# Second read of the input tokens moved from plain loads on the sync queue to row-indexed gathers issued by GpSimd, with the row table kept in SBUF

A Trainium2 kernel in raw Bass, reviewed for correctness before it was run.

## The reference

~~~python
import numpy as np
import jax
import jax.numpy as jnp
def _softmax(x, axis=-1):
    return jax.nn.softmax(x, axis=axis)
def _gelu(x):
    return jax.nn.gelu(x, approximate=True)
def _silu(x):
    return jax.nn.silu(x)
def _sigmoid(x):
    return jax.nn.sigmoid(x)
def _layernorm(x, axis=-1, eps=1e-05):
    m = jnp.mean(x, axis=axis, keepdims=True)
    v = jnp.var(x, axis=axis, keepdims=True)
    return (x - m) / jnp.sqrt(v + eps)
def _scatter_add(tgt, idx, src, axis=0):
    return tgt.at[idx].add(src)
def _segment_sum(src, seg, n):
    return jax.ops.segment_sum(src, seg, n)
kernel_name = 'mk_hybrid_d1_jaxref_r4_2a12a3'
def setup_inputs(seed: int=0):
    np.random.seed(seed)
    _w = jnp.asarray
    def _L0_attn_a_setup():
        import jax, jax.numpy as jnp
        import numpy as np
        B, T, HM = (2, 512, 256)
        HEADS = 16
        DK = HM // 2 // HEADS
        DV = HM // HEADS
        LOW_RANK = 16
        GATE_NORM = 16.0
        EPS = 1e-05
        def _ln(x, w, b):
            m = x.mean(-1, keepdims=True)
            v = ((x - m) ** 2).mean(-1, keepdims=True)
            return (x - m) * jax.lax.rsqrt(v + EPS) * w + b
        def _rms(x, w):
            return x * jax.lax.rsqrt((x * x).mean(-1, keepdims=True) + EPS) * w
        def _gla(q, k, v, gk):
            def step(S, inp):
                qt, kt, vt, gt = inp
                S = jnp.exp(gt)[..., None] * S + kt[..., None] * vt[..., None, :]
                return (S, jnp.einsum('bhk,bhkv->bhv', qt, S))
            xs = tuple((jnp.moveaxis(a, 1, 0) for a in (q, k, v, gk)))
            S0 = jnp.zeros((q.shape[0], q.shape[2], q.shape[3], v.shape[3]), q.dtype)
            _, o = jax.lax.scan(step, S0, xs)
            return jnp.moveaxis(o, 0, 1)
        key = jax.random.key(seed)
        ks = jax.random.split(key, 12)
        def p(k, shape, s=0.02):
            return jax.random.normal(k, shape, jnp.float32) * s
        return dict(x=jax.random.normal(ks[0], (B, T, HM), jnp.float32), ln_w=jnp.ones((HM,), jnp.float32), ln_b=jnp.zeros((HM,), jnp.float32), Wq=p(ks[1], (HM, HEADS * DK)), Wk=p(ks[2], (HM, HEADS * DK)), Wv=p(ks[3], (HM, HEADS * DV)), gk_w1=p(ks[4], (HM, LOW_RANK)), gk_w2=p(ks[5], (LOW_RANK, HEADS * DK)), gk_b2=jnp.zeros((HEADS * DK,), jnp.float32), Wg=p(ks[6], (HM, HEADS * DV)), rms_w=jnp.ones((DV,), jnp.float32), Wo=p(ks[7], (HEADS * DV, HM)), W1=p(ks[8], (HM, 2 * HM)), b1=jnp.zeros((2 * HM,), jnp.float32), W2=p(ks[9], (2 * HM, HM)), b2=jnp.zeros((HM,), jnp.float32))
    _L0_attn_a_in = _L0_attn_a_setup()
    def _L0_attn_b_setup():
        import jax, jax.numpy as jnp
        import numpy as np
        key = jax.random.key(seed)
        ks = jax.random.split(key, 6)
        B_, S, D, N = (8, 1024, 256, 16)
        return {'x': jax.random.normal(ks[0], (B_, S, D), dtype=jnp.float32), 'A': jax.random.normal(ks[1], (N, N), dtype=jnp.float32), 'B': jax.random.normal(ks[2], (D, N), dtype=jnp.float32), 'C': jax.random.normal(ks[3], (N, D), dtype=jnp.float32), 'W_out': jax.random.normal(ks[4], (D, D), dtype=jnp.float32) * 0.02, 'b_out': jax.random.normal(ks[5], (D,), dtype=jnp.float32) * 0.02}
    _L0_attn_b_in = _L0_attn_b_setup()
    def _L0_ffn_setup():
        import jax, jax.numpy as jnp
        import numpy as np
        K_TOP = 2
        key = jax.random.key(seed)
        k1, k2, k3 = jax.random.split(key, 3)
        B, S, H, E = (4, 512, 256, 8)
        hidden_states = jax.random.normal(k1, (B, S, H), dtype=jnp.float32)
        router_w = jax.random.normal(k2, (E, H), dtype=jnp.float32) * 0.02
        expert_weights = jax.random.normal(k3, (E, H, H), dtype=jnp.float32) * 0.02
        return {'hidden_states': hidden_states, 'router_w': router_w, 'expert_weights': expert_weights}
    _L0_ffn_in = _L0_ffn_setup()
    _d = {'L0_attn_a_x': _L0_attn_a_in['x'], 'L0_attn_a_ln_w': _L0_attn_a_in['ln_w'], 'L0_attn_a_ln_b': _L0_attn_a_in['ln_b'], 'L0_attn_a_Wq': _L0_attn_a_in['Wq'], 'L0_attn_a_Wk': _L0_attn_a_in['Wk'], 'L0_attn_a_Wv': _L0_attn_a_in['Wv'], 'L0_attn_a_gk_w1': _L0_attn_a_in['gk_w1'], 'L0_attn_a_gk_w2': _L0_attn_a_in['gk_w2'], 'L0_attn_a_gk_b2': _L0_attn_a_in['gk_b2'], 'L0_attn_a_Wg': _L0_attn_a_in['Wg'], 'L0_attn_a_rms_w': _L0_attn_a_in['rms_w'], 'L0_attn_a_Wo': _L0_attn_a_in['Wo'], 'L0_attn_a_W1': _L0_attn_a_in['W1'], 'L0_attn_a_b1': _L0_attn_a_in['b1'], 'L0_attn_a_W2': _L0_attn_a_in['W2'], 'L0_attn_a_b2': _L0_attn_a_in['b2'], 'L0_attn_b_A': _L0_attn_b_in['A'], 'L0_attn_b_B': _L0_attn_b_in['B'], 'L0_attn_b_C': _L0_attn_b_in['C'], 'L0_attn_b_W_out': _L0_attn_b_in['W_out'], 'L0_attn_b_b_out': _L0_attn_b_in['b_out'], 'L0_ffn_router_w': _L0_ffn_in['router_w'], 'L0_ffn_expert_weights': _L0_ffn_in['expert_weights']}
    _x0 = _d['L0_attn_a_x']
    _d['L0_attn_a_x'] = jax.random.normal(jax.random.fold_in(jax.random.key(seed), 1), (8, 1024, 256), dtype=_x0.dtype)
    del _x0
    return _d
def reference(L0_attn_a_x, L0_attn_a_ln_w, L0_attn_a_ln_b, L0_attn_a_Wq, L0_attn_a_Wk, L0_attn_a_Wv, L0_attn_a_gk_w1, L0_attn_a_gk_w2, L0_attn_a_gk_b2, L0_attn_a_Wg, L0_attn_a_rms_w, L0_attn_a_Wo, L0_attn_a_W1, L0_attn_a_b1, L0_attn_a_W2, L0_attn_a_b2, L0_attn_b_A, L0_attn_b_B, L0_attn_b_C, L0_attn_b_W_out, L0_attn_b_b_out, L0_ffn_router_w, L0_ffn_expert_weights):
    def _L0_attn_a_ref(x, ln_w, ln_b, Wq, Wk, Wv, gk_w1, gk_w2, gk_b2, Wg, rms_w, Wo, W1, b1, W2, b2):
        import jax, jax.numpy as jnp
        import numpy as np
        B, T, HM = (2, 512, 256)
        HEADS = 16
        DK = HM // 2 // HEADS
        DV = HM // HEADS
        LOW_RANK = 16
        GATE_NORM = 16.0
        EPS = 1e-05
        def _ln(x, w, b):
            m = x.mean(-1, keepdims=True)
            v = ((x - m) ** 2).mean(-1, keepdims=True)
            return (x - m) * jax.lax.rsqrt(v + EPS) * w + b
        def _rms(x, w):
            return x * jax.lax.rsqrt((x * x).mean(-1, keepdims=True) + EPS) * w
        def _gla(q, k, v, gk):
            def step(S, inp):
                qt, kt, vt, gt = inp
                S = jnp.exp(gt)[..., None] * S + kt[..., None] * vt[..., None, :]
                return (S, jnp.einsum('bhk,bhkv->bhv', qt, S))
            xs = tuple((jnp.moveaxis(a, 1, 0) for a in (q, k, v, gk)))
            S0 = jnp.zeros((q.shape[0], q.shape[2], q.shape[3], v.shape[3]), q.dtype)
            _, o = jax.lax.scan(step, S0, xs)
            return jnp.moveaxis(o, 0, 1)
        Bb, Tt, _ = x.shape
        h = _ln(x, ln_w, ln_b)
        q = (h @ Wq).reshape(Bb, Tt, HEADS, DK)
        k = (h @ Wk).reshape(Bb, Tt, HEADS, DK)
        v = (h @ Wv).reshape(Bb, Tt, HEADS, DV)
        gk = jax.nn.log_sigmoid(h @ gk_w1 @ gk_w2 + gk_b2) / GATE_NORM
        gk = gk.reshape(Bb, Tt, HEADS, DK)
        o = _gla(q * DK ** (-0.5), k, v, gk)
        g = (h @ Wg).reshape(Bb, Tt, HEADS, DV)
        o = _rms(o, rms_w) * (g * jax.nn.sigmoid(g))
        x = x + o.reshape(Bb, Tt, HEADS * DV) @ Wo
        h2 = _ln(x, ln_w, ln_b)
        return x + jax.nn.gelu(h2 @ W1 + b1, approximate=False) @ W2 + b2
    def _L0_attn_b_ref(x, A, B, C, W_out, b_out):
        import jax, jax.numpy as jnp
        import numpy as np
        xB = jnp.einsum('bsd,dn->sbn', x, B)
        h0 = jnp.zeros((x.shape[0], A.shape[0]), dtype=x.dtype)
        def step(h, xb_t):
            h = jnp.tanh(xb_t + h @ A.T)
            return (h, h)
        _, hs = jax.lax.scan(step, h0, xB)
        y = jnp.einsum('sbn,nd->bsd', hs, C)
        return y @ W_out.T + b_out
    def _L0_ffn_ref(hidden_states, router_w, expert_weights):
        import jax, jax.numpy as jnp
        import numpy as np
        K_TOP = 2
        B, S, H = hidden_states.shape
        x = hidden_states.reshape(-1, H)
        logits = x @ router_w.T
        probs = jax.nn.softmax(logits, axis=-1)
        topk_vals, topk_idx = jax.lax.top_k(probs, K_TOP)
        topk_w = topk_vals / (topk_vals.sum(-1, keepdims=True) + 1e-06)
        expert_out = jnp.einsum('nh,eho->eno', x, expert_weights)
        combined = jnp.take_along_axis(expert_out.transpose(1, 0, 2), topk_idx[:, :, None], axis=1)
        combined = combined.transpose(1, 0, 2)
        remap_bias = jnp.take_along_axis(probs, topk_idx, axis=1).T[:, :, None]
        weights = topk_w.T[:, :, None]
        out = ((combined + remap_bias) * weights).sum(axis=0)
        return out.reshape(B, S, H)
    x = L0_attn_a_x
    x = x + _L0_attn_a_ref(_layernorm(x, axis=-1), L0_attn_a_ln_w, L0_attn_a_ln_b, L0_attn_a_Wq, L0_attn_a_Wk, L0_attn_a_Wv, L0_attn_a_gk_w1, L0_attn_a_gk_w2, L0_attn_a_gk_b2, L0_attn_a_Wg, L0_attn_a_rms_w, L0_attn_a_Wo, L0_attn_a_W1, L0_attn_a_b1, L0_attn_a_W2, L0_attn_a_b2)
    x = x + _L0_ffn_ref(_layernorm(x, axis=-1), L0_ffn_router_w, L0_ffn_expert_weights)
    x = x + _L0_attn_b_ref(_layernorm(x, axis=-1), L0_attn_b_A, L0_attn_b_B, L0_attn_b_C, L0_attn_b_W_out, L0_attn_b_b_out)
    x = x + _L0_ffn_ref(_layernorm(x, axis=-1), L0_ffn_router_w, L0_ffn_expert_weights)
    return x
_drawn_inputs = setup_inputs
def setup_inputs(seed=0):
    import zlib
    import numpy as np
    out = dict(_drawn_inputs(seed))
    spreads = {'L0_attn_a_ln_w': (1.0, 0.2),
     'L0_attn_a_ln_b': (0.0, 0.303),
     'L0_attn_a_gk_b2': (0.0, 0.8),
     'L0_attn_a_rms_w': (1.0, 0.6),
     'L0_attn_a_b1': (0.0, 0.1),
     'L0_attn_a_b2': (0.0, 0.1)}
    factors = {'L0_attn_a_gk_w1': 8.0, 'L0_attn_a_gk_w2': 8.0, 'L0_attn_b_b_out': 4.831}
    for name, (base, spread) in spreads.items():
        noise = np.random.default_rng([zlib.crc32(name.encode()), seed]).standard_normal(out[name].shape)
        drawn = base * np.exp(spread * noise) if base else spread * noise
        out[name] = jnp.asarray(drawn.astype(out[name].dtype))
    for name, factor in factors.items():
        out[name] = (out[name] * factor).astype(out[name].dtype)
    return out
~~~

## The kernel before

This version passed the check below.

Parts that the change does not touch are left out, as marked.

~~~python
from contextlib import ExitStack
import concourse.bass as bass
import numpy as np
from concourse import mybir
F32 = mybir.dt.float32
F32R = mybir.dt.float32r
U32 = mybir.dt.uint32
ALU = mybir.AluOpType
ACT = mybir.ActivationFunctionType
AX = mybir.AxisListType
P = 128
B, T, D = 8, 1024, 256
TS = 32
ROUNDS = T // TS
TOK = B * TS
TILES = TOK // P
BQ = B // TILES
KC = D // P
HEADS, DK, DV = 16, 8, 16
HQ = 4
J = HEADS // HQ
RANK = 16
GATE_NORM = 16.0
FF = 512
FB = FF // P
E, TOPK = 8, 2
N = 16
NP = 128
NB = 3 * N
ROW_LEAD, ROW_REST = 64, 96
EPS = 1e-5
TOPK_EPS = 1e-6
QSCALE = float(DK) ** -0.5
MID = TS // 2 - 1
GMAX = 80.0 * GATE_NORM
PAIRS = E // 2
ROUTED = 32
GROUPS = TILES * PAIRS
VECTOR_GROUPS = TILES * (PAIRS - 1)
STAGES = 8
SKEW = STAGES - 1
PEELED = STAGES
BANK = {"Y0": 3, "Z": 2, "QK": 6, "VG0": 2, "VG1": 0, "KT": 6, "SD": 0, "O": 4, "OG": 7, "WO": 7, "Y1": 6, "F1A": 3,
# ... lines 44 to 46 left out
BANK_ORDER = {
# ... lines 48 to 63 left out
C_ID, C_CAUSAL, C_HEAD, C_BLOCK, C_IOTA, C_RESET = 0, 128, 160, 164, 228, 236
C_PART = C_RESET + TOK
C_END = C_PART + 3
def constants():
# ... lines 68 to 73 left out
    c[:, C_IOTA:C_IOTA + E] = np.arange(E)[None]
    c[:, C_RESET:C_RESET + TOK] = (np.arange(TOK)[None] % TS) != 0
    block = p // N
    c[:, C_PART] = block == 1
# ... lines 78 to 80 left out
def build(nc, x, wts, out):
    ctx = ExitStack()
    with ctx:
        def sb(name, shape, dt=F32):
            return ctx.enter_context(nc.sbuf_tensor(name, shape, dt))
        sems = {}
        def sem(name):
            if name not in sems:
                sems[name] = ctx.enter_context(nc.semaphore(name))
# ... lines 90 to 94 left out
        blockmask = cst[:, C_BLOCK:C_BLOCK + HQ * DV]
        iota = cst[:, C_IOTA:C_IOTA + E]
        reset = cst[:, C_RESET:C_RESET + TOK]
        keeps_rest, lead_sign, whole_sign = (cst[0:NB, C_PART + n:C_PART + n + 1] for n in range(3))
# ... lines 99 to 108 left out
        W_END = W_2 + FB * D
# ... lines 110 to 112 left out
        rw = sb("rw", [P, KC, ROUTED])
        def wcols(base, part, c, width, at, n):
            o = base + c * width + at
            return wa[:, part, o:o + n]
        xin = sb("xin", [P, TILES, D])
# ... lines 118 to 128 left out
        vrow = nc.dram_tensor("vrow", (B, TS, D), F32, kind="Internal").ap()
        arow = nc.dram_tensor("arow", (B, TS, HQ, J * TS), F32, kind="Internal").ap()
# ... lines 131 to 136 left out
        oTs = sb("oTs", [P, 2, KC, TOK], F32R)
        xag, xhat, res, xmid, y1 = (sb(n, [P, TILES, D]) for n in ("xag", "xhat", "res", "xmid", "y1"))
        st_f, mv_f, rf = sb("st_f", [P, TILES, 6]), sb("mv_f", [P, TILES, 2]), sb("rf", [P, 3, TILES])
        h2Ts = sb("h2Ts", [P, 2, KC, TOK], F32R)
        gT, gTs = sb("gT", [P, FB, TOK]), sb("gTs", [P, 2, FB, TOK], F32R)
        used = [0]
        def staged(shape):
            n = int(np.prod(shape))
            used[0] += n
            names = " ".join(f"x{k}" for k in range(len(shape)))
            return stage[:, used[0] - n:used[0]].rearrange(f"p ({names}) -> p {names}", **{f"x{k}": d for k, d in enumerate(shape)})
        class Mix:
            def __init__(self, s):
# ... lines 150 to 157 left out
                self.lg, self.mx = self.lm[:, :, 0:E], self.lm[:, :, E:E + 8]
                self.ix, self.ixf = sb(f"ix{s}", [P, TILES, 8], U32), sb(f"ixf{s}", [P, TILES, TOPK])
                self.sub, self.p = sb(f"sub{s}", [P, TILES, E + TOPK]), sb(f"p{s}", [P, TILES, E + TOPK])
                self.two, self.dens, self.invs = sb(f"two{s}", [P, TILES]), sb(f"dens{s}", [P, 2, TILES]), sb(f"invs{s}", [P, 2, TILES])
# ... lines 162 to 174 left out
        ps = ctx.enter_context(nc.psum_tensor("ps", [P, 8, 512], F32))
        SD = BANK["SD"]
# ... lines 177 to 179 left out
        def by_head(i):
            return vtok[:, i, :].rearrange("p (h j v) -> p j h v", j=J, h=HQ)
        def bt(ap):
            return ap.rearrange("p (b t) -> p b t", t=TS)
        def raw(base, n):
            return stage[:, base:base + n]
        gate_weights = [(w1T[:], wts["gk_w1T"]), (w2g[:], wts["gk_w2"])]
        early_sync = [(raw(W_Q, KC * P), wts["Wq"]), (raw(W_VG, KC * 2 * D), wts["Wvg"])]
        early_scalar = [(raw(W_K, KC * P), wts["Wk"]), (cst[:], wts["consts"]), (lnw[:], wts["ln_w"]), (lnb[:], wts["ln_b"]),
                        (b2g[:], wts["gk_b2"])]
        late_sync = [(raw(W_1, KC * FF), wts["W1"]), (rw[:, :, 0:E], wts["router_w"]), (b1[:], wts["b1"])]
        late_sync += [(cT[:, :, n * N:(n + 1) * N], wts["C"]) for n in range(3)]
        late_sync += [(bin_[:, :, n * N:(n + 1) * N], wts["Bin"]) for n in range(3)]
        late_scalar = [(rmsw[:], wts["rms_w"]), (raw(W_O, KC * D), wts["Wo"]), (raw(W_2, FB * D), wts["W2"]),
                       (woutT[:], wts["W_out"]), (b2[:], wts["b2"]), (bout[:], wts["b_out"])]
        LEAD = {w: n + 1 for n, w in enumerate(("gate", "early", "recurrence_out", "late", "experts0", "experts"))}
        REST = {w: n + 1 for n, w in enumerate(("gate", "early", "scaled_out", "late", "recurrence", "experts0", "experts"))}
        recurrence_weights = [(a_raw[m * N:(m + 1) * N, n * N:(n + 1) * N], wts["A"]) for m in range(3) for n in range(3)]
        X_FIRST = 16 * TILES * (BQ - 1)
        GATE, EARLY, LATE = (16 * len(w) for w in (gate_weights, early_sync + early_scalar, late_sync + late_scalar))
        A_LOADED = 16 * len(recurrence_weights)
        def live(it, stage):
            return not isinstance(it, int) or 0 <= it - stage < ROUNDS
        def filling(it):
            return isinstance(it, int) and it < 5
        def cnt(it, stage):
            n = it - stage + 1
            return min(max(n, 0), ROUNDS) if isinstance(it, int) else n
        def readers(it, use):
            found = {}
            for order in BANK_ORDER.values():
                uses = [u for u, _, _ in order]
                if use in uses:
                    k, at, back = uses.index(use), it, 0
                    while not isinstance(at, int) or at >= 0:
                        k, at, back = (k - 1, at, back) if k else (len(order) - 1, at - 1, back + 1)
                        _, stage_, reader = order[k]
                        if live(at, stage_):
                            name, count = done_by(reader, cnt(at, stage_))
                            age = (back + stage_, -reader[2] if isinstance(reader, tuple) else 0)
                            if name not in found or age < found[name][0]:
                                found[name] = age, count
                            break
            return [(name, count) for name, (_, count) in found.items()]
        def done_by(reader, n):
            if isinstance(reader, tuple):
                name, of_round, k = reader
                return name, (n - 1) * of_round + k
            return reader, n
        def past(count):
            return max(count, 0) if isinstance(count, int) else count
        def value(eng, count):
            return past(count) if isinstance(count, int) else eng.to_reg(count)
        def rounds(eng, body):
            for it in range(PEELED):
                body(it)
            with eng.Fori(PEELED, ROUNDS) as it:
                body(it)
            for it in range(ROUNDS, ROUNDS + SKEW):
                body(it)
        block = ctx.enter_context(nc.Block())
        def load_first(eng, dst, i, name):
            for q in range(BQ):
                eng.dma_start(dst[q * TS:(q + 1) * TS, i, :], x[i * BQ + q, 0:TS, :]).then_inc(sem(name), 16)
        @block.sync
        def _(sp):
            def load_x(dst, n, name):
                for i in range(TILES):
                    sp.dma_start(dst[:, i, :], x[i * BQ:(i + 1) * BQ, bass.ds(n * TS, TS), :]).then_inc(sem(name), 16)
            def store(n):
                for i in range(TILES):
                    sp.dma_start(out[i * BQ:(i + 1) * BQ, bass.ds(n * TS, TS), :], m2.acc[:, i, :]).then_inc(sem("stored"), 16)
            load_first(sp, xin, 0, "x_loaded")
            for dst, src in early_sync:
                sp.dma_start(dst, src).then_inc(sem("early"), 16)
            for i in range(TILES):
                load_first(sp, xag, i, "x_again")
            sp.wait_ge(sem("pads_zero"), 1)
            sp.wait_ge(sem("early"), EARLY)
            for dst, src in late_scalar + late_sync[:6]:
                sp.dma_start(dst, src).then_inc(sem("late"), 16)
            sp.wait_ge(sem("spread_zero"), 1)
            def spread_v():
                for h in range(HQ):
                    cols = slice(h * J * DV, (h + 1) * J * DV)
                    sp.dma_start(vx[h * TS:(h + 1) * TS, :, h, :], vrow[:, :, cols].rearrange("b s c -> s b c")).then_inc(sem("v_spread"), 16)
            def spread_scores():
                for h in range(HQ):
                    sp.dma_start(atx[h * TS:(h + 1) * TS], arow[:, :, h, :].rearrange("b s c -> s b c")).then_inc(sem("att_spread"), 16)
            def body(it):
                c0, c2, c7 = (cnt(it, k) for k in (0, 2, 7))
                if live(it, 2):
                    spread, last, written = value(sp, c2), value(sp, c2 - 1), value(sp, c2 * 16)
                    sp.wait_ge(sem("pads_zero"), 1)
                    sp.wait_ge(sem("O11"), last)
                    sp.wait_ge(sem("vt1"), spread)
                    sp.wait_ge(sem("vt0"), spread)
                    sp.dma_start(vrow.rearrange("(i q) s c -> (q s) i c", q=BQ), vtok[:]).then_inc(sem("v_out"), 16)
                    sp.wait_ge(sem("pads_zero"), 1)
                    sp.wait_ge(sem("v_out"), written)
                    spread_v()
                    masked, kept = value(sp, 2 * c2), value(sp, c2 * 16)
                    sp.wait_ge(sem("pads_zero"), 1)
                    sp.wait_ge(sem("att"), masked)
                    sp.dma_start(arow.rearrange("(i q) s h c -> (q s) i (h c)", q=BQ), att[:].rearrange("p i h c -> p i (h c)")).then_inc(sem("att_out"), 16)
                    sp.wait_ge(sem("pads_zero"), 1)
                    sp.wait_ge(sem("att_out"), kept)
                    spread_scores()
                if live(it, 0) and not (isinstance(it, int) and it == 0):
                    sp.wait_ge(sem("y0"), past(TILES * (c0 - 1)))
                    load_x(xin, it, "x_loaded")
                if isinstance(it, int) and it == 1:
                    for dst, src in late_sync[6:]:
                        sp.dma_start(dst, src).then_inc(sem("late"), 16)
                    for dst, src in recurrence_weights:
                        sp.dma_start(dst, src).then_inc(sem("a_loaded"), 16)
                if isinstance(it, int) and it == 2:
                    sp.wait_ge(sem("weights_rest"), REST["late"])
                    sp.dma_start(stage[:].rearrange("p (c e d) -> p c e d", c=KC, e=E), wts["experts"]).then_inc(sem("experts"), 16)
                if live(it, 2) and not (isinstance(it, int) and it == 2):
                    sp.wait_ge(sem("res"), past(c2 - 1))
                    load_x(xag, it - 2, "x_again")
                if live(it, 7):
                    sp.wait_ge(sem("acc2"), c7 * VECTOR_GROUPS * 2)
                    store(it - 7)
            rounds(sp, body)
            sp.wait_ge(sem("stored"), 16 * TILES * ROUNDS)
        @block.gpsimd
        def _(pool):
            g = nc.gpsimd
            g.memset(mhalf[:], -0.5)
            g.memset(one[:], 1.0)
            g.memset(bin_[:, :, NB:NP], 0.0)
            g.memset(aT[:].bitcast(F32), 0.0)
            g.memset(cw[:].bitcast(F32), 0.0)
            g.memset(rw[:], 0.0)
            g.memset(hs[0:ROW_LEAD].bitcast(F32), 0.0)
            g.memset(elast[:], 0.0).then_inc(sem("zeros"), 1)
            pool.wait_ge(sem("zeros"), 1)
            g.memset(hs[ROW_LEAD:P].bitcast(F32), 1.0).then_inc(sem("zeros"), 1)
            pool.wait_ge(sem("zeros"), 2)
            g.memset(state[:], 0.0).then_inc(sem("pads_zero"), 1)
            pool.wait_ge(sem("pads_zero"), 1)
            pool.wait_ge(sem("spread_zero"), 1)
            def rstd(mv, buf, name, count, shift=False):
                g.tensor_scalar(buf[:, 0, :], mv[:, :, 1], EPS, 1.0, ALU.add, ALU.mult).then_inc(sem(f"var_{name}"), 1)
                pool.wait_ge(sem(f"var_{name}"), count)
                g.tensor_tensor(buf[:, 1, :], buf[:, 0, :], mhalf[:, 0:TILES], ALU.pow).then_inc(sem(f"rstd_{name}"), 1)
                if shift:
                    pool.wait_ge(sem(f"rstd_{name}"), count)
                    g.tensor_tensor(buf[:, 0, :], buf[:, 1, :], mv[:, :, 0], ALU.mult).then_inc(sem(f"mr_{name}"), 1)
                    target = value(pool, count)
                    pool.wait_ge(sem("pads_zero"), 1)
                    pool.wait_ge(sem(f"mr_{name}"), target)
                    g.tensor_scalar(buf[:, 2, :], buf[:, 0, :], -1.0, 1.0, ALU.mult, ALU.mult).then_inc(sem(f"shift_{name}"), 1)
            def inner_rstd(count):
                STEPS = 4
                rstd(mv_a, ra, "a", count)
                pool.wait_ge(sem("rstd_a"), count)
                g.tensor_tensor(ra[:, 2, :], ra[:, 1, :], ra[:, 1, :], ALU.mult).then_inc(sem("inner_step"), 1)
                pool.wait_ge(sem("inner_step"), past((count - 1) * STEPS + 1))
                g.tensor_tensor(ra[:, 3, :], ra[:, 2, :], mv_a[:, :, 1], ALU.mult).then_inc(sem("inner_step"), 1)
                target = value(pool, (count - 1) * STEPS + 2)
                pool.wait_ge(sem("pads_zero"), 1)
                pool.wait_ge(sem("inner_step"), target)
                g.tensor_scalar(ra[:, 4, :], ra[:, 3, :], EPS, 1.0, ALU.add, ALU.mult).then_inc(sem("inner_step"), 1)
                pool.wait_ge(sem("inner_step"), past((count - 1) * STEPS + 3))
                g.tensor_tensor(ra[:, 5, :], ra[:, 4, :], mhalf[:, 0:TILES], ALU.pow).then_inc(sem("inner_step"), 1)
                pool.wait_ge(sem("inner_step"), past(count * STEPS))
                g.tensor_tensor(ra[:, 6, :], ra[:, 5, :], ra[:, 1, :], ALU.mult).then_inc(sem("rstd_inner"), 1)
            def start_acc(m, i, count):
                g.tensor_tensor(m.part[:, i, 0, :], m.part[:, i, 0, :], m.part[:, i, 1, :], ALU.add).then_inc(sem(f"part{m.s}"), 1)
                pool.wait_ge(sem(f"part{m.s}"), past((count - 1) * TILES + i + 1))
                g.tensor_tensor(m.acc[:, i, :], m.x[:, i, :], m.part[:, i, 0, :], ALU.add).then_inc(sem(f"acc_start{m.s}"), 1)
            def keep_norm(count):
                pool.wait_ge(sem("rstd_inner"), count)
                pool.wait_ge(sem("xhat"), past(TILES * (count - 1)))
                g.tensor_tensor(nrm[:, 1, :], ra[:, 1, :], one[:, 0:TILES], ALU.mult)
                g.tensor_tensor(nrm[:, 0, :], mv_a[:, :, 0], one[:, 0:TILES], ALU.mult).then_inc(sem("nrm"), 1)
            def gated(count):
                pool.wait_ge(sem("onorm"), count)
                g.tensor_tensor(og[:].rearrange("p i d -> p (i d)"), onorm[:].rearrange("p h v -> p (h v)"),
                                     sg[:].rearrange("p i d -> p (i d)"), ALU.mult).then_inc(sem("og"), 1)
            def body(it):
                c0, c1, c2, c3, c4, c5, c6, c7 = (cnt(it, k) for k in range(STAGES))
                if live(it, 3) and filling(it):
                    gated(c3)
                if live(it, 2):
                    keep_norm(c2)
                    pool.wait_ge(sem("emid"), c2)
                    pool.wait_ge(sem("elast"), past(c2 - 1))
                    pool.wait_ge(sem("smid"), past(c2 - 1))
                    g.tensor_tensor(dec[:], emid[:], elast[:], ALU.mult).then_inc(sem("dec"), 1)
                if live(it, 3) and not filling(it):
                    gated(c3)
                if live(it, 7):
                    pool.wait_ge(sem("scaled2"), c7 * 2 * TILES)
                    start_acc(m2, 1, c7)
# ... lines 378 to 382 left out
                if live(it, 1):
                    target = value(pool, c1)
                    pool.wait_ge(sem("pads_zero"), 1)
                    pool.wait_ge(sem("mv_a"), target)
                    inner_rstd(c1)
                if live(it, 6):
                    target = value(pool, c6)
                    pool.wait_ge(sem("pads_zero"), 1)
                    pool.wait_ge(sem("mv_m2"), target)
                    rstd(m2.mv, m2.r, "m2", c6, True)
                if live(it, 4):
                    target = value(pool, c4)
                    pool.wait_ge(sem("pads_zero"), 1)
                    pool.wait_ge(sem("mv_m1"), target)
                    rstd(m1.mv, m1.r, "m1", c4, True)
                if live(it, 3):
                    pool.wait_ge(sem("x1"), past(c3 - 1))
                    g.tensor_tensor(res[:], xag[:], b2[:].unsqueeze(1).broadcast_to([P, TILES, D]), ALU.add).then_inc(sem("res"), 1)
                if live(it, 2):
                    pool.wait_ge(sem("smid"), c2)
                    pool.wait_ge(sem("dstate"), c2)
                    g.tensor_tensor(state[:], smid[:], dstate[:], ALU.add).then_inc(sem("state"), 1)
                if live(it, 3) and filling(it):
                    pool.wait_ge(sem("mv_f"), c3)
                    rstd(mv_f, rf, "f", c3)
                if live(it, 3):
                    pool.wait_ge(sem("xmid"), c3)
                    pool.wait_ge(sem("res"), c3)
                    g.tensor_tensor(res[:], res[:], xmid[:], ALU.add).then_inc(sem("res_mid"), 1)
                if live(it, 2):
                    pool.wait_ge(sem("dec"), c2)
                    g.tensor_tensor(elast[:], eq[:, :, TS - 1], one[:, 0:1].broadcast_to([P, B]), ALU.mult).then_inc(sem("elast"), 1)
                if live(it, 3) and not filling(it):
                    target = value(pool, c3)
                    pool.wait_ge(sem("pads_zero"), 1)
                    pool.wait_ge(sem("mv_f"), target)
                    rstd(mv_f, rf, "f", c3)
                if live(it, 4):
                    pool.wait_ge(sem("scaled1"), past((c4 - 1) * 2 * TILES + 2))
                    start_acc(m1, 0, c4)
                if live(it, 2):
                    target = value(pool, c2)
                    pool.wait_ge(sem("pads_zero"), 1)
                    pool.wait_ge(sem("oss"), target)
                    g.tensor_scalar(omean[:], oss[:], 1.0 / DV, EPS, ALU.mult, ALU.add).then_inc(sem("omean"), 1)
                if live(it, 4):
                    pool.wait_ge(sem("scaled1"), c4 * 2 * TILES)
                    start_acc(m1, 1, c4)
                if live(it, 2):
                    pool.wait_ge(sem("omean"), c2)
                    g.tensor_tensor(orstd[:], omean[:], mhalf[:], ALU.pow).then_inc(sem("orstd"), 1)
                if live(it, 6):
                    pool.wait_ge(sem("scaled2"), past((c6 - 1) * 2 * TILES + 2))
                    pool.wait_ge(sem("stored"), past((c6 - 1) * 16 * TILES))
                    start_acc(m2, 0, c6)
                if live(it, 4):
                    target = value(pool, c4)
                    pool.wait_ge(sem("pads_zero"), 1)
                    pool.wait_ge(sem("mv_r"), target)
                    rstd(mv_r, rr, "r", c4, True)
            rounds(pool, body)
        @block.scalar
        def _(act):
            a = nc.scalar
            load_first(act, xin, 1, "x_loaded")
            for dst, src in gate_weights:
                act.dma_start(dst, src).then_inc(sem("gate"), 16)
# ... lines 450 to 455 left out
            a.activation(wa[:, 0, 0:W_O], raw(0, W_O), ACT.Copy).then_inc(sem("weights_lead"), 1)
            act.wait_ge(sem("pads_zero"), 1)
            def split_late():
                act.wait_ge(sem("weights_psum"), 2)
# ... lines 460 to 506 left out
            def body(it):
# ... lines 508 to 519 left out
                if live(it, 3):
# ... lines 521 to 524 left out
                    mask_queries(3).then_inc(sem("qx"), 1)
                    if isinstance(it, int) and it == 3:
                        split_late()
                if live(it, 6):
                    state_of(0, c6)
                    state_of(1, c6)
                if live(it, 4):
                    act.wait_ge(sem("OG"), c4)
                    a.activation(oTs[:, 0], by_chunk("OG"), ACT.Copy).then_inc(sem("oT_lead"), 1)
                    if isinstance(it, int) and it == 4:
                        split_experts(0)
                        split_experts(1)
# ... lines 537 to 706 left out
        def _(dve):
            v = nc.vector
            v.memset(vx[:], 0.0).then_inc(sem("spread_zero"), 1)
            dve.wait_ge(sem("spread_zero"), 1)
            dve.wait_ge(sem("pads_zero"), 1)
            def split_early():
                dve.wait_ge(sem("weights_lead"), LEAD["gate"])
# ... lines 714 to 722 left out
            def split_recurrence():
                dve.wait_ge(sem("weights_lead"), LEAD["recurrence_out"])
                dve.wait_ge(sem("a_loaded"), A_LOADED)
                v.tensor_scalar(a_signed, a_lead.bitcast(F32), lead_sign, None, ALU.mult).then_inc(sem("signed"), 1)
                v.tensor_scalar(cw_signed, cw_lead.bitcast(F32), lead_sign, None, ALU.mult).then_inc(sem("signed"), 1)
                dve.wait_ge(sem("signed"), 2)
                v.tensor_tensor(cw[ROW_REST:ROW_REST + 1, :], bout[ROW_REST:ROW_REST + 1, :], bout_lead.bitcast(F32), ALU.subtract)
                v.scalar_tensor_tensor(aT[0:NB, 0:NB], a_raw, whole_sign, a_signed, ALU.mult, ALU.add)
                v.scalar_tensor_tensor(cw[0:NB, :], ps[0:NB, BANK["RB"], 0:D], whole_sign, cw_signed, ALU.mult, ALU.add).then_inc(sem("weights_rest"), 1)
            def split_state(k, count):
                dve.wait_ge(sem("rnn_tanh"), past((count - 1) * TS + k + 1))
# ... lines 734 to 744 left out
            def moments(st, mv, name, count):
                target = value(dve, count)
                dve.wait_ge(sem("pads_zero"), 1)
                dve.wait_ge(sem(f"st_{name}"), target)
                for i in range(TILES):
                    ins = v.bn_aggr(mv[:, i, :], st[:, i, :])
# ... lines 751 to 753 left out
            def combine(m, k, half, bank, count):
# ... lines 755 to 759 left out
                v.scalar_tensor_tensor(m.acc[:, i, :], ps[:, bank, half * D:(half + 1) * D], m.coef[:, i, e:e + 1],
                                            m.acc[:, i, :], ALU.mult, ALU.add).then_inc(sem(f"acc{m.s}"), 1)
            WEIGH = 8
            def top_two(m, bank, count):
                pieces = ps[:, bank, TOK:2 * TOK].rearrange("p (i s w) -> p i s w", i=TILES, w=ROUTED)[:, :, :, 0:E]
                v.tensor_reduce(m.lg, pieces.rearrange("p i s e -> p i e s"), AX.X, ALU.add).then_inc(sem(f"lg{m.s}"), 1)
                target = value(dve, count)
                dve.wait_ge(sem("pads_zero"), 1)
                dve.wait_ge(sem(f"lg{m.s}"), target)
                for i in range(TILES):
                    ins = v.max(m.mx[:, i, :], m.lg[:, i, :])
                ins.then_inc(sem(f"mx{m.s}"), 1)
            def below_top(m, count):
                target = value(dve, count)
                dve.wait_ge(sem("pads_zero"), 1)
                dve.wait_ge(sem(f"mx{m.s}"), target)
                for i in range(TILES):
                    ins = v.max_index(m.ix[:, i, :], m.mx[:, i, :], m.lg[:, i, :])
                v.tensor_tensor(m.sub[:], m.lm[:, :, 0:E + TOPK], m.mx[:, :, 0:1].broadcast_to([P, TILES, E + TOPK]),
                                     ALU.subtract).then_inc(sem(f"sub{m.s}"), 1)
            def denominators(m, count):
                v.tensor_copy(m.ixf[:], m.ix[:, :, 0:TOPK]).then_inc(sem(f"weigh{m.s}"), 1)
                v.tensor_reduce(m.dens[:, 0, :], m.p[:, :, 0:E], AX.X, ALU.add)
                v.tensor_tensor(m.two[:], m.p[:, :, E], m.p[:, :, E + 1], ALU.add).then_inc(sem(f"weigh{m.s}"), 1)
                dve.wait_ge(sem(f"weigh{m.s}"), past((count - 1) * WEIGH + 1))
                slots = [P, TOPK, TILES, E]
                v.tensor_tensor(m.oh[:], iota.unsqueeze(1).unsqueeze(1).broadcast_to(slots),
                                     m.ixf[:].rearrange("p i k -> p k i").unsqueeze(3).broadcast_to(slots), ALU.is_equal).then_inc(sem(f"weigh{m.s}"), 1)
                dve.wait_ge(sem(f"weigh{m.s}"), past((count - 1) * WEIGH + 2))
                v.scalar_tensor_tensor(m.dens[:, 1, :], m.dens[:, 0, :], TOPK_EPS, m.two[:], ALU.mult, ALU.add).then_inc(sem(f"weigh{m.s}"), 1)
                dve.wait_ge(sem(f"weigh{m.s}"), past((count - 1) * WEIGH + 4))
                v.reciprocal(m.invs[:], m.dens[:]).then_inc(sem(f"weigh{m.s}"), 1)
            def weights(m, count):
# ... lines 793 to 802 left out
                dve.wait_ge(sem(f"weigh{m.s}"), past((count - 1) * WEIGH + 8))
                v.tensor_reduce(m.bias[:], m.pw[:], AX.X, ALU.add).then_inc(sem(f"coef{m.s}"), 1)
            def mask_scores(j):
                return v.tensor_tensor(att[:].rearrange("p i h (j t) -> p j (i h) t", j=J)[:, j:j + 2],
# ... lines 807 to 810 left out
            def body(it):
# ... lines 812 to 841 left out
                if live(it, 1):
                    dve.wait_ge(sem("x_loaded"), c1 * 16 * TILES + X_FIRST)
                    dve.wait_ge(sem("nrm"), past(c1 - 1))
                    stats(xin, st_a, "a")
# ... lines 846 to 860 left out
                if live(it, 2):
                    dve.wait_ge(sem("vt1"), c2)
                    dve.wait_ge(sem("og"), past(c2 - 1))
                    v.scalar_tensor_tensor(sg[:, 1, :], th[:, 1, :], 1.0, ps[:, BANK["VG1"], D:2 * D], ALU.add, ALU.mult).then_inc(sem("sg1"), 1)
                    if isinstance(it, int) and it == 2:
                        scale_out()
# ... lines 867 to 881 left out
                if live(it, 2):
                    dve.wait_ge(sem("vt0"), c2)
                    v.scalar_tensor_tensor(sg[:, 0, :], th[:, 0, :], 1.0, ps[:, BANK["VG0"], D:2 * D], ALU.add, ALU.mult).then_inc(sem("sg0"), 1)
                if live(it, 6):
                    dve.wait_ge(sem("RO"), c6)
                    dve.wait_ge(sem("x2b"), c6)
                    v.tensor_tensor(m2.x[:].rearrange("p i d -> p (i d)"), ps[:, BANK["RO"], :], x2b[:].rearrange("p i d -> p (i d)"), ALU.add).then_inc(sem("x3"), 1)
                if live(it, 5):
                    split_state(0, c5)
# ... lines 891 to 902 left out
                if live(it, 4):
                    dve.wait_ge(sem("F2"), c4)
                    dve.wait_ge(sem("res_mid"), c4)
                    v.tensor_tensor(m1.x[:].rearrange("p i d -> p (i d)"), ps[:, BANK["F2"], :], res[:].rearrange("p i d -> p (i d)"), ALU.add).then_inc(sem("x1"), 1)
                if live(it, 5):
                    split_state(2, c5)
# ... lines 909 to 925 left out
                if live(it, 2):
# ... lines 927 to 929 left out
                    dve.wait_ge(sem("state"), past(c2 - 1))
                    v.tensor_tensor(dstate[:].rearrange("p (i q) c -> p i q c", q=BQ),
                                         ps[:, SD:SD + BQ, TOK:TOK + TILES * HQ * DV].rearrange("p q (i c) -> p i q c", i=TILES),
                                         blockmask.unsqueeze(1).unsqueeze(1).broadcast_to([P, TILES, BQ, HQ * DV]),
                                         ALU.mult).then_inc(sem("dstate"), 1)
                    if isinstance(it, int) and it == 2:
                        split_late()
                        split_recurrence()
                if live(it, 5):
                    split_state(6, c5)
                if live(it, 1):
                    normed(y0, xin, mv_a[:, :, 0], ra[:, 6, :], 1).then_inc(sem("y0"), 1)
                    if isinstance(it, int) and it == 1:
                        split_early()
                if live(it, 3):
                    dve.wait_ge(sem("WO"), c3)
                    dve.wait_ge(sem("res_mid"), past(c3 - 1))
                    v.tensor_tensor(xmid[:].rearrange("p i d -> p (i d)"), ps[:, BANK["WO"], :], xhat[:].rearrange("p i d -> p (i d)"), ALU.add).then_inc(sem("xmid"), 1)
                if live(it, 5):
                    split_state(7, c5)
# ... lines 950 to 971 left out
                if live(it, 1):
                    dve.wait_ge(sem("hT0"), c1)
                    rest(hTs, by_chunk("Y0"), "hTs")
                    if isinstance(it, int) and it == 3:
                        split_experts(0)
                if live(it, 4):
# ... lines 978 to 988 left out
                    weights(m1, c4)
                if live(it, 5):
                    split_state(12, c5)
                if live(it, 6):
                    dve.wait_ge(sem("lead2"), c6)
                    rest(m2.yT, by_chunk("T2"), "yT2")
                if live(it, 5):
                    split_state(13, c5)
                    split_state(14, c5)
                if live(it, 4):
                    dve.wait_ge(sem("acc_start1"), past((c4 - 1) * TILES + 1))
                    dve.wait_ge(sem("moe1"), past((c4 - 1) * GROUPS + 2))
                    combine(m1, 1, 0, BANK["G1_1"], c4)
                    combine(m1, 1, 1, BANK["G1_1"], c4)
                if live(it, 5):
                    split_state(15, c5)
                if live(it, 2):
                    dve.wait_ge(sem("nrm"), c2)
                    dve.wait_ge(sem("x_again"), c2 * 16 * TILES + X_FIRST)
                    normed(xhat, xag, nrm[:, 0, :], nrm[:, 1, :], 0).then_inc(sem("xhat"), 1)
                if live(it, 3):
                    dve.wait_ge(sem("h2T0"), c3)
                    rest(h2Ts, by_chunk("Y1"), "h2Ts")
                if live(it, 4):
                    dve.wait_ge(sem("moe1"), past((c4 - 1) * GROUPS + 3))
                    combine(m1, 2, 0, BANK["G1_2"], c4)
                if live(it, 5):
                    split_state(16, c5)
                if live(it, 4):
                    combine(m1, 2, 1, BANK["G1_2"], c4)
                if live(it, 6):
                    dve.wait_ge(sem("L2"), c6)
                    top_two(m2, BANK["L2"], c6)
                if live(it, 5):
                    split_state(17, c5)
                if live(it, 6):
                    below_top(m2, c6)
                if live(it, 2):
                    dve.wait_ge(sem("osq"), c2)
                    v.tensor_reduce(oss[:], osq[:], AX.X, ALU.add).then_inc(sem("oss"), 1)
                    if isinstance(it, int) and it == 3:
                        split_experts(1)
                if live(it, 5):
# ... lines 1032 to 1048 left out
                if live(it, 1):
                    dve.wait_ge(sem("glog"), c1)
                    dve.wait_ge(sem("emid"), past(c1 - 1))
                    v.tensor_tensor_scan(gcum[:], reset, glog[:], 0.0, ALU.mult, ALU.add).then_inc(sem("gcum"), 1)
                if live(it, 4):
                    combine(m1, 5, 1, BANK["G1_5"], c4)
                if live(it, 5):
                    split_state(20, c5)
                if live(it, 2):
                    normed(xhat, xag, nrm[:, 0, :], nrm[:, 1, :], 1).then_inc(sem("xhat"), 1)
                if live(it, 4):
                    dve.wait_ge(sem("moe1"), past((c4 - 1) * GROUPS + 7))
# ... lines 1061 to 1083 left out
        def _(pe):
# ... lines 1085 to 1088 left out
            ins.then_inc(sem("weights_psum"), 1)
            pe.wait_ge(sem("pads_zero"), 1)
            pe.wait_ge(sem("early"), EARLY)
            def recurrence_out():
# ... lines 1093 to 1163 left out
            def body(it):
# ... lines 1165 to 1292 left out
                if live(it, 2):
                    pe.wait_ge(sem("pads_zero"), 1)
                    pe.wait_ge(sem("qx"), masked)
                    pe.wait_ge(sem("smid"), held)
# ... lines 1297 to 1321 left out
                if live(it, 2):
                    target = value(pe, c2)
                    pe.wait_ge(sem("pads_zero"), 1)
                    pe.wait_ge(sem("ktok"), target)
                    state_update(0)
                    state_update(1).then_inc(sem("DS1"), 1)
# ... lines 1328 to 1458 left out
def kernel(**inputs):
# ... lines 1460 to 1483 left out
    drams = {k[3:]: nc.dram_tensor(k, v.shape, _mybir.dt.from_np(v.dtype), kind="ExternalInput").ap() for k, v in arrays.items()}
    out = nc.dram_tensor("out", (B, T, D), _mybir.dt.float32, kind="ExternalOutput").ap()
# ... lines 1486 to 1490 left out
~~~

## The change

The second copy of each round's tokens, `xag`, is now fetched by GpSimd with two indirect DMAs per round instead of by plain loads on the sync queue. A small U32 table `row` holds the flat row number of `x` for every partition and tile. It is built once with `iota` and moved on by `TS` rows after each round's gathers have landed. This frees the sync queue of the second load and removes its wait on `res`; the `x_again` counts are rebased to 32 per round.

~~~diff
--- before.py
+++ after.py
@@ -195,8 +195,10 @@
         LEAD = {w: n + 1 for n, w in enumerate(("gate", "early", "recurrence_out", "late", "experts0", "experts"))}
         REST = {w: n + 1 for n, w in enumerate(("gate", "early", "scaled_out", "late", "recurrence", "experts0", "experts"))}
         recurrence_weights = [(a_raw[m * N:(m + 1) * N, n * N:(n + 1) * N], wts["A"]) for m in range(3) for n in range(3)]
         X_FIRST = 16 * TILES * (BQ - 1)
+        rows_x = x.rearrange("b t d -> (b t) d")
+        row = sb("row", [P, 2, TILES], U32)
         GATE, EARLY, LATE = (16 * len(w) for w in (gate_weights, early_sync + early_scalar, late_sync + late_scalar))
         A_LOADED = 16 * len(recurrence_weights)
         def live(it, stage):
             return not isinstance(it, int) or 0 <= it - stage < ROUNDS
@@ -251,10 +253,8 @@
                     sp.dma_start(out[i * BQ:(i + 1) * BQ, bass.ds(n * TS, TS), :], m2.acc[:, i, :]).then_inc(sem("stored"), 16)
             load_first(sp, xin, 0, "x_loaded")
             for dst, src in early_sync:
                 sp.dma_start(dst, src).then_inc(sem("early"), 16)
-            for i in range(TILES):
-                load_first(sp, xag, i, "x_again")
             sp.wait_ge(sem("pads_zero"), 1)
             sp.wait_ge(sem("early"), EARLY)
             for dst, src in late_scalar + late_sync[:6]:
                 sp.dma_start(dst, src).then_inc(sem("late"), 16)
@@ -295,11 +295,8 @@
                         sp.dma_start(dst, src).then_inc(sem("a_loaded"), 16)
                 if isinstance(it, int) and it == 2:
                     sp.wait_ge(sem("weights_rest"), REST["late"])
                     sp.dma_start(stage[:].rearrange("p (c e d) -> p c e d", c=KC, e=E), wts["experts"]).then_inc(sem("experts"), 16)
-                if live(it, 2) and not (isinstance(it, int) and it == 2):
-                    sp.wait_ge(sem("res"), past(c2 - 1))
-                    load_x(xag, it - 2, "x_again")
                 if live(it, 7):
                     sp.wait_ge(sem("acc2"), c7 * VECTOR_GROUPS * 2)
                     store(it - 7)
             rounds(sp, body)
@@ -320,8 +317,11 @@
             pool.wait_ge(sem("zeros"), 2)
             g.memset(state[:], 0.0).then_inc(sem("pads_zero"), 1)
             pool.wait_ge(sem("pads_zero"), 1)
             pool.wait_ge(sem("spread_zero"), 1)
+            for q in range(BQ):
+                g.iota(row[q * TS:(q + 1) * TS, 0, :], [[BQ * T, TILES]], base=q * T, channel_multiplier=1)
+            g.iota(row[:, 1, :], [[0, TILES]], base=TS, channel_multiplier=0).then_inc(sem("row"), 1)
             def rstd(mv, buf, name, count, shift=False):
                 g.tensor_scalar(buf[:, 0, :], mv[:, :, 1], EPS, 1.0, ALU.add, ALU.mult).then_inc(sem(f"var_{name}"), 1)
                 pool.wait_ge(sem(f"var_{name}"), count)
                 g.tensor_tensor(buf[:, 1, :], buf[:, 0, :], mhalf[:, 0:TILES], ALU.pow).then_inc(sem(f"rstd_{name}"), 1)
@@ -355,8 +355,20 @@
                 pool.wait_ge(sem("rstd_inner"), count)
                 pool.wait_ge(sem("xhat"), past(TILES * (count - 1)))
                 g.tensor_tensor(nrm[:, 1, :], ra[:, 1, :], one[:, 0:TILES], ALU.mult)
                 g.tensor_tensor(nrm[:, 0, :], mv_a[:, :, 0], one[:, 0:TILES], ALU.mult).then_inc(sem("nrm"), 1)
+            def read_again(count):
+                target = value(pool, past(count - 1))
+                pool.wait_ge(sem("pads_zero"), 1)
+                pool.wait_ge(sem("res"), target)
+                pool.wait_ge(sem("row"), count)
+                for i in range(TILES):
+                    g.indirect_dma_start(xag[:, i, :], None, rows_x, bass.IndirectOffsetOnAxis(ap=row[:, 0, i:i + 1], axis=0)).then_inc(sem("x_again"), 16)
+            def next_rows(count):
+                target = value(pool, count * 16 * TILES)
+                pool.wait_ge(sem("pads_zero"), 1)
+                pool.wait_ge(sem("x_again"), target)
+                g.tensor_tensor(row[:, 0], row[:, 0], row[:, 1], ALU.add).then_inc(sem("row"), 1)
             def gated(count):
                 pool.wait_ge(sem("onorm"), count)
                 g.tensor_tensor(og[:].rearrange("p i d -> p (i d)"), onorm[:].rearrange("p h v -> p (h v)"),
                                      sg[:].rearrange("p i d -> p (i d)"), ALU.mult).then_inc(sem("og"), 1)
@@ -398,8 +410,10 @@
                 if live(it, 3):
                     pool.wait_ge(sem("x1"), past(c3 - 1))
                     g.tensor_tensor(res[:], xag[:], b2[:].unsqueeze(1).broadcast_to([P, TILES, D]), ALU.add).then_inc(sem("res"), 1)
                 if live(it, 2):
+                    read_again(c2)
+                if live(it, 2):
                     pool.wait_ge(sem("smid"), c2)
                     pool.wait_ge(sem("dstate"), c2)
                     g.tensor_tensor(state[:], smid[:], dstate[:], ALU.add).then_inc(sem("state"), 1)
                 if live(it, 3) and filling(it):
@@ -416,8 +430,10 @@
                     target = value(pool, c3)
                     pool.wait_ge(sem("pads_zero"), 1)
                     pool.wait_ge(sem("mv_f"), target)
                     rstd(mv_f, rf, "f", c3)
+                if live(it, 2):
+                    next_rows(c2)
                 if live(it, 4):
                     pool.wait_ge(sem("scaled1"), past((c4 - 1) * 2 * TILES + 2))
                     start_acc(m1, 0, c4)
                 if live(it, 2):
@@ -1003,9 +1019,9 @@
                 if live(it, 5):
                     split_state(15, c5)
                 if live(it, 2):
                     dve.wait_ge(sem("nrm"), c2)
-                    dve.wait_ge(sem("x_again"), c2 * 16 * TILES + X_FIRST)
+                    dve.wait_ge(sem("x_again"), c2 * 16 * TILES)
                     normed(xhat, xag, nrm[:, 0, :], nrm[:, 1, :], 0).then_inc(sem("xhat"), 1)
                 if live(it, 3):
                     dve.wait_ge(sem("h2T0"), c3)
                     rest(h2Ts, by_chunk("Y1"), "h2Ts")
~~~

## The check

The check is the build for the chip, then a run in the instruction-level simulator with its race detector on. The run must end, and the outputs must be finite and agree with the reference within bounds. The ways it can end:

A. it passes
B. a data race: two accesses to the same memory (SBUF, PSUM or DRAM) that nothing orders, a PSUM bank conflict among them
C. a semaphore race: a wait that different increments can meet, or an increment or clear that is not ordered with a wait and can change what the wait sees
D. deadlock or hang: instructions wait on each other for ever, whether the build finds the cycle, the simulator stops, or the run times out
E. NaN or inf turns up in an output or on the way
F. wrong values: finite, but they differ from the reference by more than the check allows
G. a read of memory that was never written or still holds another tile's data, or an access out of bounds
H. the build refuses the kernel: no space, an operand or instruction that the hardware rules do not allow, or a check of the builder such as low-precision accumulation
I. the chip stops the program with an error

## The review, before the run

**Row numbers.** Partition `p = q*TS + t` of tile `i` holds batch `i*BQ + q`, so its flat row is `(i*4+q)*1024 + 32n + t`.
- The four iotas use `base=q*T`, step `BQ*T` = 4096 over `TILES`, and `channel_multiplier=1`. This gives `q*1024 + t + 4096*i`, correct for n = 0 if the channel is counted from the slice's first partition.
- If the channel were the absolute partition, quadrant q would read 32q rows too far.
- No line of the kernel settles this, as it has no earlier `iota` instruction. Splitting by `q` with these bases is what a relative count needs.
- All of `row[:, 0]` and `row[:, 1]` is written before use.

**Advance.** `next_rows` adds 32 once per round, so `read_again(c2)` uses `32*(c2-1)`. The last gather's largest row is 7*1024 + 31*32 + 31 = 8191, inside the 8192 rows. The 32nd advance is never used. The Trainium skill's GPSIMD Engine Reference calls an all-32-bit-integer add on this engine exact, and the values are small anyway.

**`row` hazards.**
- The last iota raises `row` to 1, and each `next_rows(count)` raises it to count+1. `read_again(count)` waits `sem("row")` >= count, so the gather reads finished indices.
- Only the fifth iota increments. The kernel already relies on one increment closing a run of Pool writes, in the opening memsets and in `keep_norm`.
- The add in place waits `x_again` >= 32*count first, so no gather still reads the table.

**`x_again` counts.** There are two DMAs of 16 per round, so 32*c2, and DVE waits `c2 * 16 * TILES`. The `X_FIRST` term of 96 belonged to the eight opening loads, which are gone, so dropping it is right. Round count+1 is issued only after the Pool has seen 32*count, so increments of two rounds never mix. The wait covers both tiles, and the second `normed` follows on the same engine.

**Reuse of `xag`.** It has two visible readers.
- DVE's `normed` for the previous round is ordered by `keep_norm`'s wait on `xhat` >= 2*(count-1), earlier in the same Pool trip.
- The Pool's `res` add is ordered by `sem("res")` >= c2-1, which equals c3. That add is issued just above `read_again` in the same trip.
- The `res` add reads data that the previous trip's `next_rows` has already waited for.

**Boundaries.** Stage 2 is live for it = 2..33, giving c2 = 1..32. At it = 2 the `res` target is 0, and waits of 0 already occur, as for `elast`. In the loop, `value` takes a register and `row` takes an expression, and both forms are already in use.

**Deadlock.** DVE's `x_again` wait now depends on the Pool reaching `read_again`.
- Before that point the Pool waits on, among others, `mv_a`, `mv_m2`, `mv_m1` and `x1`. `x1` stands earlier in the DVE body than the `xhat` step. The moments are in left-out lines, but the `lead2` wait and `weights(m1, c4)`, both ahead of the `xhat` step, need the norms computed from `mv_m2` and `mv_m1`.
- `y0` already made DVE depend on the Pool passing `scaled2` and `inner_rstd`.
- `next_rows` waits only on a DMA that is already issued. `acc_start1` comes later on the Pool but needs nothing past that DMA.
- No cycle shows.

**Build.** The argument order is out, out offset, source, source offset. Each index AP is [128, 1] and each destination [128, 256]. `rows_x` is the whole contiguous input, so axis 0 strides 256 elements. The skill's DMA: Bandwidth & Descriptors page assigns indirect copies to GpSimd. The table adds 16 bytes per partition and one semaphore. U32 as the iota and index dtype is plausible but has no precedent in the visible code.

**Least trusted:** the `iota` lines, for the channel origin on a partition slice and for the dtype.

A 0.76, B 0.03, C 0.02, D 0.03, E 0.01, F 0.06, G 0.02, H 0.06, I 0.01.

Forecast: A.

## The result

The version failed with a data race.

~~~text
RaceCondition: Serialization hazard (Pool instruction with Q7 core 0 writing SBUF partitions 32-47 then Pool instruction with Q7 core 2 writing SBUF partitions 32-47): the earlier instruction is Pool instruction #17 and engine Pool is only synchronized with Pool instructions through #14 when the current instruction issues; two Q7 cores both reading, or both writing, the same 16 SBUF partitions at the same time can corrupt data and hang the Pool engine (seen on trn2 hardware). Make the Pool engine wait for the earlier instruction's completion before it issues the current one.
Earlier instruction:
I-381 :  PL Iota out=[dt.uint32@row_set+128:[[4, 32], [1, 2]]] pattern=[[4096, 2]] base=1024 channel_multiplier=1 
Current instruction:
I-384 :  PL Iota out=[dt.uint32@row_set+2:[[4, 128], [1, 2]]] pattern=[[0, 2]] base=32 channel_multiplier=0  update:S[row]++1
~~~

## The repair

A later version passed the same check. Against the failing version:

~~~diff
--- before.py
+++ after.py
@@ -313,19 +313,21 @@
             g.memset(hs[0:ROW_LEAD].bitcast(F32), 0.0)
             g.memset(elast[:], 0.0).then_inc(sem("zeros"), 1)
             pool.wait_ge(sem("zeros"), 1)
             g.memset(hs[ROW_LEAD:P].bitcast(F32), 1.0).then_inc(sem("zeros"), 1)
             pool.wait_ge(sem("zeros"), 2)
             g.memset(state[:], 0.0).then_inc(sem("pads_zero"), 1)
             pool.wait_ge(sem("pads_zero"), 1)
             pool.wait_ge(sem("spread_zero"), 1)
             for q in range(BQ):
-                g.iota(row[q * TS:(q + 1) * TS, 0, :], [[BQ * T, TILES]], base=q * T, channel_multiplier=1)
+                ins = g.iota(row[q * TS:(q + 1) * TS, 0, :], [[BQ * T, TILES]], base=q * T, channel_multiplier=1)
+            ins.then_inc(sem("rows_first"), 1)
+            pool.wait_ge(sem("rows_first"), 1)
             g.iota(row[:, 1, :], [[0, TILES]], base=TS, channel_multiplier=0).then_inc(sem("row"), 1)
             def rstd(mv, buf, name, count, shift=False):
                 g.tensor_scalar(buf[:, 0, :], mv[:, :, 1], EPS, 1.0, ALU.add, ALU.mult).then_inc(sem(f"var_{name}"), 1)
                 pool.wait_ge(sem(f"var_{name}"), count)
                 g.tensor_tensor(buf[:, 1, :], buf[:, 0, :], mhalf[:, 0:TILES], ALU.pow).then_inc(sem(f"rstd_{name}"), 1)
                 if shift:
                     pool.wait_ge(sem(f"rstd_{name}"), count)
                     g.tensor_tensor(buf[:, 0, :], buf[:, 1, :], mv[:, :, 0], ALU.mult).then_inc(sem(f"mr_{name}"), 1)
                     target = value(pool, count)
~~~

## Why

**What the message names.** `row` holds 2 × 2 = 4 elements per partition. The earlier instruction starts at element 128, which is partition 32, column 0. It covers 32 partitions, with `base=1024`, which is `q * T` for q = 1. The current instruction starts at element 2, which is the second plane, on all 128 partitions with `base=32`, which is `TS`. So the pair is the second trip of

`g.iota(row[q * TS:(q + 1) * TS, 0, :], [[BQ * T, TILES]], base=q * T, channel_multiplier=1)`

and the line after that loop,

`g.iota(row[:, 1, :], [[0, TILES]], base=TS, channel_multiplier=0).then_inc(sem("row"), 1)`.

The instruction numbers agree: I-381 is q = 1, I-382 and I-383 are q = 2 and q = 3, and I-384 is the full-height iota.

**Why two writes to different bytes collide.** The two planes of `row` share no byte. The hazard concerns which Q7 core writes which partitions. The message puts core 0 on partitions 32-47 for the earlier instruction and core 2 for the current one. This fits cores counted from an instruction's own first partition, 16 partitions each:
- q = 0 starts at partition 0, so core 0 has 0-15 and core 1 has 16-31. The full-height iota uses the same cores there, so there is no conflict.
- q = 1 starts at 32, so core 0 has 32-47 and core 1 has 48-63. The full-height iota gives these to cores 2 and 3.
- q = 2 and q = 3 put cores 0 and 1 on 64-95 and 96-127, which the full-height iota gives to cores 4 to 7.

The four sliced iotas touch disjoint partitions, so they do not conflict with one another. No wait stands between the loop and the full-height iota. Core 2 has no work in q = 1 to q = 3 and can start the last iota while core 0 is still writing partitions 32-47. By the same count q = 2 and q = 3 conflict with it too; the message prints only one pair.

The sliced iotas do not conflict with the full-height `state` memset before them, because `pool.wait_ge(sem("pads_zero"), 1)` stands between.

**The repair.** It keeps the last sliced iota in `ins`, adds `ins.then_inc(sem("rows_first"), 1)`, and puts `pool.wait_ge(sem("rows_first"), 1)` before the full-height iota. Under the mapping above all four sliced iotas run on cores 0 and 1. Each core takes its instructions in order, so completion of q = 3 implies that q = 0 to q = 2 are finished. Cores 2 to 7 then cannot start the last iota early. This is a cure, since it adds the missing order. Every line of the repair serves it.

Nothing in the gathers, the `x_again` counts, `next_rows` or the removed sync loads was changed. The repaired version passed with them as they stood. Its agreement with the reference also shows that in the simulator `iota` on a slice counts channels from the slice's first partition, and that U32 was accepted.

**Not settled.** How the tool numbers Pool instructions (#14, #17) cannot be reconstructed from the printed lines. Building the table from instructions that give the same core to the same partitions throughout might also avoid the conflict; that is not run.

## On a chip

The tool message says that such a pair can corrupt data and hang the Pool engine, and that this was seen on trn2 hardware, so it is more than a checker's rule. The Trainium skill's GPSIMD Engine Reference supports the mechanism, since nothing holds one core back until another has finished the previous Pool instruction, though it describes stale reads and not two writers. It gives core k a fixed block of 16 partitions, so the count from an instruction's first partition rests on the tool message. Whether these small iotas would overlap in time on a chip is not shown.

## The review in hindsight

The wrong step is under "`row` hazards": "Only the fifth iota increments. The kernel already relies on one increment closing a run of Pool writes, in the opening memsets and in `keep_norm`." It assumed that Pool instructions without a wait between them are safe as long as their bytes differ and a later reader waits. It never asked which core writes which partitions.

The cited memsets do not support that when read closely. `g.memset(hs[ROW_LEAD:P].bitcast(F32), 1.0)` is the one opening memset that starts off partition 0, at 64. It has `pool.wait_ge(sem("zeros"), 1)` before it and `pool.wait_ge(sem("zeros"), 2)` after it. The memsets with no wait between them are `hs[0:ROW_LEAD]`, whole tiles and a column slice. The new code copied the unfenced form for slices starting at 32, 64 and 96.

The review did pick the `iota` lines as the least trusted, but for channel origin and dtype, and the repaired run shows both to be sound in the simulator. It gave B 0.03. Its checks of the row arithmetic, the `x_again` counts and the reuse of `xag` were not contradicted.

## What to carry to other kernels

When two GpSimd instructions, each with all its operands starting on one partition, have no wait between them, adjacent or not, and cover some of the same partitions but start at different ones, work out the Q7 core for each block of 16, counting from each instruction's first partition. If the core changes for any block that both write or both read, a semaphore wait or an explicit drain is needed between them, even when the bytes written are disjoint; a read of what another core wrote needs one too. When new code extends a run of unfenced instructions, look at where the existing code does place waits and ask what is special about those instructions.
